# Adaptive-norm attention with query-key norm, then a ternary-weight feed-forward block

A Trainium2 kernel in raw Bass, and a series of changes to it. Each change is traced through the code, then its result is given.

Each engine runs its own in-order `iteration(i)`, which works on five batches at once: `late`, `ffn`, `att`, `qkv` and `pre` are batches i - 2 to i + 2. The PE forms row-maximum products (`group_max`), scores, values, projections and transposes in eight PSUM banks that the stages share; `YT` and `MB` are further names for some of them. ACT applies exp, gelu and squares and writes the high fp16 halves, the DVE writes the low halves, maxima and normalisations, and Pool adds up hidden sums. Semaphores alone order the engines, with thresholds counted over all batches by `nth(b, per, k)`. Bank `T`, and `FB[1]` for the turn `("y", 1)`, are used in numbered turns: `turned` counts the PE's fills and `unturned` the DVE's last reads.

## The inputs

The reference program's inputs, by name, type and shape:

~~~text
x: float32 [16, 256, 512]
cond_2048: float32 [16, 512]
L0_cond_W_emb: float32 [512, 1024]
L0_cond_b_emb: float32 [1024]
L0_cond_g_norm: float32 [512]
L0_cond_W_qkv: float32 [512, 1536]
L0_cond_g_q: float32 [32]
L0_cond_g_k: float32 [32]
L0_cond_W_out: float32 [512, 512]
L0_ffn_w_fc: float32 [2048, 512]
L0_ffn_w_proj: float32 [512, 2048]
~~~

## The kernel

This version passes the check below. Parts that the changes do not touch are left out, as marked.

~~~python
from contextlib import ExitStack
import concourse.bass as bass
from concourse import mybir
F32 = mybir.dt.float32
F16 = mybir.dt.float16
BF16 = mybir.dt.bfloat16
ACT = mybir.ActivationFunctionType
ALU = mybir.AluOpType
AX = mybir.AxisListType.X
P = 128
B, N, D = 16, 256, 512
HEADS = 16
DH = D // HEADS
F = 4 * D
TT = N // P
KT = D // P
FT = F // P
HPG = P // DH
GROUPS = HEADS // HPG
QKV_W = 3 * D
EPS = 1e-6
LOGIT_SCALE = DH ** -0.5
UNITS = FT // 2
VW = DH + 1
MROW = 3 * DH
STACK_ROWS = MROW + 1
ROW_COPIES = 4
LO_Q, HI_Q, HI_K, LO_K = range(4)
V_SCALE = 16.0
WO_SCALE = 16.0
XN_SCALE = 16.0
XQ_SCALE = 16.0
WQ_SCALE = 64.0
QKV_SCALE = XQ_SCALE * WQ_SCALE
Y_SCALE = V_SCALE * WO_SCALE
PIECES = [(0, 0), (0, 1), (1, 0), (1, 1)]
MSX_UNIT, MAX_TURN_UNIT = 2, 4
MAX_BEFORE_LOW = [(8, 9, 10, 11), (12, 13), (14, 15), (), (), (), (), ()]
BEHIND = 2
QKV = [[("qkv", n, k) for k in range(KT)] for n in range(4)]
V = [[("v", t, k) for k in range(KT)] for t in range(TT)]
PROJ0, PROJ1 = [[("proj", t, e) for e in range(UNITS)] for t in range(TT)]
FILLER = [QKV[1][0:2], QKV[1][2:4], PROJ1[0:2], PROJ1[2:4],
          PROJ1[4:5], QKV[2][0:2], QKV[2][2:4], PROJ1[5:6],
          QKV[3][0:2], QKV[3][2:4], PROJ1[6:7], PROJ1[7:8],
          V[0][0:3], PROJ0[0:2], V[0][3:4], []]
END = V[1][0:1] + [HEADS - 2] + V[1][1:2] + [HEADS - 1] + V[1][2:4]
SQUARE_AT = {0: 0, 2: 1, 7: 2, 10: 3}
NORM_AT = {3: 0, 5: 1, 9: 2, 12: 3}
FIRST_FILLER = {0: QKV[1], 1: QKV[2], 2: QKV[3], 5: V[0][0:2], 6: V[0][2:4], 9: V[1][0:2], 10: V[1][2:4]}
FIRST_SQUARE_AT, FIRST_NORM_AT = {0: 0, 1: 1, 4: 2, 6: 3}, {3: 0, 5: 1, 7: 2, 9: 3}
TURN_AT = {4: ("piece", 0), 6: ("heads", 0), 7: ("piece", 1), 8: ("rms", 0), 10: ("heads", 1),
           11: ("piece", 2), 12: ("stats", 0), 13: ("piece", 3), 14: ("heads", 2)}
FOLD_AT, RMS_AT, RS2_AT, STAT_AT, OUT1_AT = 11, 3, 12, 14, 14
HSQ_AT = {1: (0,), 2: (1,), 3: (2,), 4: (3,), 5: (4,), 6: (5,), 8: (6,), 9: (7,)}
SUMS_BEFORE = {0: [("h", n) for n in range(1, 6)], 7: [("h", 6), ("h", 7)] + [("q", n) for n in range(1, 5)],
               10: [("q", n) for n in range(5, 8)]}
SUMS_AFTER_LOW = 5
MAGIC = 1.5 * 2.0 ** 23
WO_AT = {9: "add", 10: "hi", 14: "lo"}
FC_ABS_AT, FC_SUM_AT = {0: 1, 2: 2, 5: 3}, 12
FC_ROUND_UNIT = {0: 0, 1: 1, 2: 2, 3: 3}
PROJ_ABS_UNIT, PROJ_ABS_AT, PROJ_SUM_AT = {4: 0, 5: 1}, {1: 2, 3: 3}, 5
PROJ_ROUND_AT = {7: 0, 9: 1, 11: 2, 13: 3}
FC_AT, PROJ_AT = {1: 0, 2: 1, 5: 2, 6: 3}, {8: 0, 10: 1, 12: 2, 14: 3}
WQ_LOW_UNIT = 2
COLSUM_AT = 1
def place(h):
    return h % HPG * GROUPS + h // HPG
def nth(b, per, k):
    return b * per + k
def tile_no(t):
    return TT - t
def live(b):
    return b is not None and not (isinstance(b, int) and b < 0)
def stages(i):
    if not isinstance(i, int):
        return i - 2, i - 1, i, i + 1, i + 2
    return tuple(b if 0 <= b < B else None for b in range(i - 2, i + 3))
def first(b):
    return isinstance(b, int) and b == 0
def filler(i, h):
    return FIRST_FILLER.get(h, []) if isinstance(i, int) and i < 0 else FILLER[h]
def square_at(b):
    return FIRST_SQUARE_AT if first(b) else SQUARE_AT
def norm_at(b):
    return FIRST_NORM_AT if first(b) else NORM_AT
def turn_uses(i):
    _, ffn, att, qkv, pre = stages(i)
    runs = {"y": ffn, "stats": ffn, "max": att, "heads": att, "piece": qkv, "rms": pre}
    uses = [("y", 0), ("y", 1), ("max", 0)] + [TURN_AT[slot] for slot in sorted(TURN_AT)] + [("heads", 3)]
    return [use for use in uses if runs[use[0]] is not None]
FULL = len(turn_uses(1))
def turn_base(i):
    if isinstance(i, int):
        return sum(len(turn_uses(j)) for j in range(-2, i))
    return (i - 1) * FULL + turn_base(1)
def turn(i, use):
    return turn_base(i) + turn_uses(i if isinstance(i, int) else 1).index(use)
def adaln_ffn_kernel(nc, x, xT, condT, w_emb, b_emb, g_norm, g_qk, w_qkv, w_out, w_fcT, w_projT, out):
    with ExitStack() as ctx:
        def sb(name, shape, dt=F32):
            return ctx.enter_context(nc.sbuf_tensor(name, shape, dt))
        def bank(name):
            return ctx.enter_context(nc.psum_tensor(name, [P, 512], F32))
        def sem(name):
            return ctx.enter_context(nc.semaphore(name))
# ... lines 108 to 191 left out
        QB = [bank("QA"), bank("QB")]
        T = bank("T")
        FB = [bank("F0"), bank("F1")]
        YT = [T, FB[1]]
        SB = [bank("SA"), bank("SB")]
        PV = bank("PV")
        MB = [[FB[1], PV, QB[0], QB[1]]] * 2 + [[SB[0], PV, QB[0], QB[1]]] * 2
# ... lines 199 to 300 left out
        def piece_bank(b, n):
            return SB[n - 2] if first(b) and n >= 2 else QB[n % 2]
        def nothing():
            pass
        C_POOL = 7
# ... lines 306 to 313 left out
            def fc_weights(ks):
                for k in ks:
                    sp.dma_start(ffn_raw[0][k], w_fcT[k * P:(k + 1) * P, :]).then_inc(ld_fc[k], 16)
# ... lines 317 to 380 left out
        def _(pool):
# ... lines 382 to 392 left out
            def first_weights():
                pool.wait_ge(emb_done, 1)
                pool.wait_ge(rqk_r, 4)
                pool.memset(stk[MROW:STACK_ROWS, :, 1, :], 1.0).then_inc(s_ones, 1)
            def iteration(i):
# ... lines 398 to 403 left out
                def add_h(n):
                    pool.wait_ge(gelu_r, nth(ffn, UNITS, n + 1))
                    if n > 1:
                        pool.wait_ge(sumh_r, nth(ffn, UNITS - 1, n - 1))
                    pool.tensor_tensor(acc[:, 0, :], hg[:, 0, :] if n == 1 else acc[:, 0, :], hg[:, n, :], ALU.add
                                       ).then_inc(sumh_r, 1)
                def add_q(n):
                    pool.wait_ge(hsq_r, nth(ffn, UNITS, n + 1))
                    if n > 1:
                        pool.wait_ge(sumq_r, nth(ffn, UNITS - 1, n - 1))
                    pool.tensor_tensor(acc[:, 1, :], hq[:, 0, :] if n == 1 else acc[:, 1, :], hq[:, n, :], ALU.add
                                       ).then_inc(sumq_r, 1)
                if ffn is not None:
# ... lines 417 to 422 left out
                    else:
                        pool.wait_ge(hlo_r, nth(ffn, UNITS, SUMS_AFTER_LOW))
                for h in range(HEADS):
                    if ffn is not None and att is not None:
# ... lines 427 to 444 left out
        def _(pe):
# ... lines 446 to 458 left out
            mm.then_inc(emb_turned, 1)
            def weight_sums(w):
                pe.wait_ge(s_abs, 4 * (w + 1))
                pe.matmul(FB[w][:, 0:4], ones[:, :], parts[:, w, :], start=True, stop=True).then_inc(s_tot, 1)
            def column_sums():
                pe.wait_ge(s_tern, 8)
                pe.wait_ge(gelu_r, UNITS)
                for k in range(FT):
                    mm = pe.matmul(FB[0][:, :], ones16[:, :], proj_t[:, k, :], start=(k == 0), stop=(k == FT - 1))
                mm.then_inc(s_cs, 1)
            def split_mm(dst, x_hi, x_lo, w_hi, w_lo, first, last):
                pe.matmul(dst, x_hi, w_hi, start=first, stop=False)
                pe.matmul(dst, x_hi, w_lo, start=False, stop=False)
                return pe.matmul(dst, x_lo, w_hi, start=False, stop=last)
            def qkv_mm(dst, t, n, k):
                return split_mm(dst, xn_hi[:, k, t * P:(t + 1) * P], xn_lo[:, k, t * P:(t + 1) * P],
                                wq_hi[:, k, n * D:(n + 1) * D], wq_lo[:, k, n * D:(n + 1) * D],
                                k == 0, k == KT - 1)
            def iteration(i):
                late, ffn, att, qkv, pre = stages(i)
                def open_turn(use):
                    before = turn(i, use)
                    if not (isinstance(before, int) and before == 0):
                        pe.wait_ge(unturned, before)
# ... lines 483 to 490 left out
                def second(b, t, e):
                    if e == 0:
                        pe.wait_ge(gelu_r, nth(b, UNITS, UNITS))
                        pe.wait_ge(hlo_r, nth(b, UNITS, UNITS))
                    for k in range(2 * e, 2 * e + 2):
                        col = (k % 2) * N + t * P
                        pe.matmul(FB[t][:, :], hs[:, 0, k // 2, col:col + P], proj_t[:, k, :],
                                  start=(k == 0), stop=False)
                        mm = pe.matmul(FB[t][:, :], hs[:, 1, k // 2, col:col + P], proj_t[:, k, :],
                                       start=False, stop=(k == FT - 1))
                    if e == UNITS - 1:
                        mm.then_inc(proj_done, 1)
                def y_turn(t):
                    pe.wait_ge(xn1_r, nth(ffn, TT, t + 1))
                    if t == 0:
                        open_turn(("y", 0))
                    elif att is not None:
                        pe.wait_ge(max_r, nth(att, HEADS, HPG + 1))
                    else:
                        pe.wait_ge(res_r, nth(ffn - 1, TT, 1))
                    for k in range(KT):
                        mm = pe.transpose(YT[t][:, k * P:(k + 1) * P], xn1[:, t, k * P:(k + 1) * P], ident[:, :])
                    mm.then_inc(turned, 1)
                def group_max(g):
                    if g == 0:
                        pe.wait_ge(qkhi_r, nth(att, 4, 4))
                        pe.wait_ge(vlo_r, nth(att, TT, TT))
                        if live(att - 1):
                            pe.wait_ge(o_r, nth(att - 1, GROUPS, GROUPS))
                        if ffn is not None and live(ffn - 1):
                            pe.wait_ge(res_r, nth(ffn - 1, TT, 1))
                        elif ffn is not None:
                            pe.wait_ge(s_gam, 3)
                    else:
                        pe.wait_ge(max_r, nth(att, HEADS, HPG * g))
                    if g == 2:
                        if ffn is not None:
                            pe.wait_ge(xn1_r, nth(ffn, TT, 1))
                        else:
                            pe.wait_ge(qkn_r, 4)
                    for t in range(TT):
                        for j in range(HPG):
                            rows = slice(DH * j, DH * j + DH)
                            mm = pe.matmul(MB[g][j][:, t * N:(t + 1) * N], qkT[rows, g, HI_Q, t * P:(t + 1) * P],
                                           qkT[rows, g, HI_K, :], start=True, stop=True)
                    mm.then_inc(max_done, 1)
                def scores(h):
                    if h < GROUPS:
                        pe.wait_ge(dma_stk[h], nth(att, 16 * ROW_COPIES, 16 * ROW_COPIES))
                    if h == 0:
                        pe.wait_ge(dma_m, nth(att, 16, 16))
                        if isinstance(att, int) and att == 0:
                            pe.wait_ge(s_ones, 1)
                    if h < 2:
                        pe.wait_ge(max_r, nth(att, HEADS, HEADS))
                    else:
                        pe.wait_ge(plo_r, nth(att, HEADS, h - 1))
                    for t in range(TT):
                        mm = pe.matmul(SB[h % 2][:, t * N:(t + 1) * N], stk[0:STACK_ROWS, place(h), 1, t * P:(t + 1) * P],
                                       stk[0:STACK_ROWS, place(h), 0, :], start=True, stop=True)
                    mm.then_inc(s_done, 1)
# ... lines 552 to 573 left out
                def between(item):
                    kind, n, c = item
                    if kind == "qkv" and qkv is not None:
                        t, w = PIECES[n]
                        if n == 0 and c == 0:
                            pe.wait_ge(xlo_r, nth(qkv, KT, KT))
                        if c == 0:
                            if first(qkv):
                                pe.wait_ge(wq_l, w + 1)
                            elif n >= 2:
                                pe.wait_ge(qkn_r, nth(qkv, 4, n - 1))
                            elif att is not None:
                                pe.wait_ge(max_r, nth(att, HEADS, HEADS))
                        mm = qkv_mm(piece_bank(qkv, n)[:, :], t, w, c)
                        if c == KT - 1:
                            mm.then_inc(qk_done, 1)
                    if kind == "proj" and ffn is not None:
                        if isinstance(ffn, int) and ffn == 0:
                            if n == 1:
                                pe.wait_ge(s_tern, 8)
                            else:
                                pe.wait_ge(s_cs, 2)
                        second(ffn, n, c)
                    if kind == "v" and qkv is not None:
                        value_proj(n, c)
                if ffn is not None:
                    pe.wait_ge(unturned, turn_base(i) - 1)
                    if isinstance(ffn, int) and ffn == 0:
                        pe.wait_ge(wo_h, 2)
                    for t, k in [(0, k) for k in range(KT - 1)] + [(1, 0), (0, KT - 1)] + [(1, k) for k in range(1, KT)]:
# ... lines 604 to 606 left out
                            pe.wait_ge(plo_r, nth(ffn, HEADS, HEADS - 1 + t))
                        if att is not None and (t, k) == (1, 0):
                            group_max(0)
                        mm = split_mm(SB[t][:, :], oT_hi[:, k, t * P:(t + 1) * P], oT_lo[:, k, t * P:(t + 1) * P],
                                      wo_hi[:, k, :], wo_lo[:, k, :], k == 0, k == KT - 1)
                        if k == KT - 1:
                            mm.then_inc(y_done, 1)
                elif att is not None:
                    group_max(0)
                if att is not None:
                    group_max(1)
                if late is not None:
                    second(late, 0, 2)
                    second(late, 0, 3)
                if ffn is not None:
                    y_turn(0)
                if late is not None:
                    second(late, 0, 4)
                if ffn is not None:
                    y_turn(1)
                if late is not None:
                    second(late, 0, 5)
                    second(late, 0, 6)
                    second(late, 0, 7)
                if att is not None:
                    group_max(2)
                for n in range(UNITS):
                    if ffn is not None:
                        if n == 0:
                            pe.wait_ge(unturned, turn(i, ("y", 1)) + 1)
                        if n >= 2:
                            pe.wait_ge(gelu_r, nth(ffn, UNITS, n - 1))
                        elif late is not None:
                            pe.wait_ge(res_r, nth(late, TT, n + 1))
                        for m in range(2):
                            dst = FB[(n + 1) % 2][:, m * N:(m + 1) * N]
                            for k in range(KT):
                                w = fc_t[:, k, (2 * n + m) * P:(2 * n + m + 1) * P]
                                pe.matmul(dst, w, yT_hi[:, k, :], start=(k == 0), stop=False)
                                mm = pe.matmul(dst, w, yT_lo[:, k, :], start=False, stop=(k == KT - 1))
                        mm.then_inc(fc_done, 1)
                    if att is not None and n == 1:
                        group_max(3)
                    if n == MAX_TURN_UNIT and att is not None:
                        pe.wait_ge(max_r, nth(att, HEADS, HEADS))
                        open_turn(("max", 0))
                        for t in range(TT):
                            mm = pe.transpose(T[0:HEADS, t * P:(t + 1) * P], rowmax[:, t, :], ident[:, :])
                        mm.then_inc(turned, 1)
                for item in QKV[0]:
                    between(item)
                for h in range(HEADS):
                    if att is not None:
                        scores(h)
                    if isinstance(i, int) and i == 0 and h == PROJ_SUM_AT:
                        weight_sums(1)
                    if isinstance(i, int) and i == 1 and h == COLSUM_AT:
                        column_sums()
                    if isinstance(i, int) and i == -1 and h == FC_SUM_AT:
                        weight_sums(0)
                    for item in filler(i, h):
                        between(item)
                    if att is not None and h >= BEHIND:
                        values(h - BEHIND)
                    kind, n = TURN_AT.get(h, (None, 0))
                    if kind == "piece" and qkv is not None:
                        pe.wait_ge(qkn_r, nth(qkv, 4, n + 1))
                        open_turn(("piece", n))
                        for k in range(KT):
                            mm = pe.transpose(T[:, k * P:(k + 1) * P], qkn[:, n % 2, k * P:(k + 1) * P], ident[:, :])
                        mm.then_inc(turned, 1)
                    if kind == "rms" and pre is not None:
                        pe.wait_ge(rx_r, nth(pre, 1, 1))
                        open_turn(("rms", 0))
# ... lines 681 to 683 left out
                        mm.then_inc(turned, 1)
                    if kind == "heads" and att is not None:
                        heads_turn(n)
                    if kind == "stats" and ffn is not None:
                        pe.wait_ge(fold_r, nth(ffn, 1, 1))
                        open_turn(("stats", 0))
# ... lines 690 to 694 left out
                for item in END:
                    if isinstance(item, tuple):
                        if not first(qkv):
                            between(item)
# ... lines 699 to 704 left out
        def _(act):
            def qkv_weights():
                for w in range(3):
                    act.wait_ge(ld_wq[w], 16)
                    act.activation(wq_hi[:, :, w * D:(w + 1) * D], wq_raw[w].rearrange("p (k n) -> p k n", k=KT),
                                   ACT.Identity, scale=WQ_SCALE).then_inc(wq_h, 1)
            def magnitudes(w, k):
                act.wait_ge((ld_fc, ld_proj)[w][k], 16)
                if w or k:
                    act.wait_ge(s_abs, 4 * w + k)
                act.activation(acc[:, :, :].rearrange("p s n -> p (s n)").bitcast(BF16), ffn_raw[w][k], ACT.Abs,
                               accum_out=parts[:, w, k:k + 1]).then_inc(s_abs, 1)
            def rounded(w, k):
                act.wait_ge(s_thr, 2 * (w + 1))
                act.wait_ge(s_abs, 4 * w + 4)
                act.activation(ffn_raw[w][k], ffn_raw[w][k], ACT.Identity, bias=magic[:, 0:1],
                               scale=inv[:, w:w + 1]).then_inc(s_round, 1)
            def iteration(i):
# ... lines 723 to 736 left out
                if ffn is not None:
                    for t in range(TT):
                        act.wait_ge(turned, turn(i, ("y", t)) + 1)
                        if live(ffn - 1) and t == 0:
                            act.wait_ge(fc_done, nth(ffn - 1, UNITS, UNITS))
                        act.activation(yT_hi[:, :, t * P:(t + 1) * P], YT[t][:, :].rearrange("p (k n) -> p k n", k=KT),
                                       ACT.Copy).then_inc(yhi_r, 1)
# ... lines 744 to 752 left out
                if ffn is not None:
                    act.preload_act_table(ACT.Gelu)
                if isinstance(i, int) and i == -1:
                    magnitudes(0, 0)
                for n in range(UNITS):
                    if isinstance(i, int) and i == 0 and n in FC_ROUND_UNIT:
                        rounded(0, FC_ROUND_UNIT[n])
                    if isinstance(i, int) and i == 0 and n in PROJ_ABS_UNIT:
                        magnitudes(1, PROJ_ABS_UNIT[n])
                    if ffn is not None:
                        act.wait_ge(fc_done, nth(ffn, UNITS, n + 1))
                        if live(ffn - 1) and n == 0:
                            act.wait_ge(hlo_r, nth(ffn - 1, UNITS, UNITS))
                            act.wait_ge(sumh_r, nth(ffn - 1, UNITS - 1, UNITS - 1))
                        act.activation(hg[:, n, :], FB[(n + 1) % 2][:, :], ACT.Gelu, scale=g_fc16[:, 0:1]
                                       ).then_inc(gelu_r, 1)
                        act.wait_ge(gelu_r, nth(ffn, UNITS, n + 1))
                        if live(ffn - 1) and n == 0:
                            act.wait_ge(proj_done, nth(ffn - 1, TT, TT))
                        act.activation(hs[:, 0, n, :], hg[:, n, :], ACT.Identity, scale=g_inv[:, 0:1]
                                       ).then_inc(hhi_r, 1)
                        if att is None:
                            square_hidden(ffn, n)
                for h in range(HEADS):
                    if isinstance(i, int) and i == -1 and WO_AT.get(h) == "hi":
                        act.wait_ge(wo_i, KT)
                        act.activation(wo_hi[:, :, :].rearrange("p k n -> p (k n)"), wo_raw, ACT.Identity,
                                       scale=WO_SCALE).then_inc(wo_h, 1)
                    if att is not None:
                        act.wait_ge(s_done, nth(att, HEADS, h + 1))
                        src = SB[h % 2][:, :]
                        act.activation(src, src, ACT.Exp, scale=LOGIT_SCALE).then_inc(p32_r, 1)
                        if h > BEHIND:
                            act.wait_ge(pv_done, nth(att, HEADS, h - BEHIND))
                        elif live(att - 1):
                            act.wait_ge(pv_done, nth(att - 1, HEADS, HEADS))
                        act.wait_ge(p32_r, nth(att, HEADS, h + 1))
                        act.activation(p_hi[:, h % (BEHIND + 1), :, :].rearrange("p k n -> p (k n)"), src, ACT.Copy
                                       ).then_inc(phi_r, 1)
                        if ffn is not None:
                            for n in HSQ_AT.get(h, ()):
                                square_hidden(ffn, n)
                    if isinstance(i, int) and i == 0 and h in PROJ_ABS_AT:
                        magnitudes(1, PROJ_ABS_AT[h])
                    if isinstance(i, int) and i == 0 and h in PROJ_ROUND_AT:
                        rounded(1, PROJ_ROUND_AT[h])
                    if qkv is not None and h in square_at(qkv):
# ... lines 800 to 803 left out
                        act.activation(sq[:, n % 2, :, 0:DH],
                                       piece_bank(qkv, n)[:, :].rearrange("p (h d) -> p h d", h=HEADS),
                                       ACT.Square, scale=DH ** -0.5).then_inc(qsq_r, 1)
                    if isinstance(i, int) and i == -1 and h in FC_ABS_AT:
                        magnitudes(0, FC_ABS_AT[h])
                    kind, n = TURN_AT.get(h, (None, 0))
                    if kind == "piece" and qkv is not None:
                        t, w = PIECES[n]
                        act.wait_ge(turned, turn(i, ("piece", n)) + 1)
# ... lines 813 to 823 left out
                if qkv is not None:
                    value_hi(qkv, 1)
            def square_hidden(b, n):
                if live(b - 1) and n == 0:
                    act.wait_ge(sumq_r, nth(b - 1, UNITS - 1, UNITS - 1))
                act.activation(hq[:, n, :], hg[:, n, :], ACT.Square).then_inc(hsq_r, 1)
            def value_hi(b, t):
                act.wait_ge(vproj_done, nth(b, TT, t + 1))
                if live(b - 1):
                    act.wait_ge(pv_done, nth(b - 1, HEADS, HEADS))
                act.activation(v_hi[:, t, :, 0:DH], QB[t][:, :].rearrange("p (h d) -> p h d", h=HEADS),
                               ACT.Copy, scale=V_SCALE / QKV_SCALE).then_inc(vhi_r, 1)
            def heads_hi(i, att, g):
                act.wait_ge(turned, turn(i, ("heads", g)) + 1)
                if live(att - 1) and g == 0:
                    act.wait_ge(y_done, nth(att - 1, TT, TT))
                act.activation(oT_hi[:, g, :], T[:, 0:N], ACT.Copy).then_inc(ohi_r, 1)
# ... lines 841 to 843 left out
        def _(dve):
# ... lines 845 to 859 left out
            def wq_low(w):
                dve.wait_ge(wq_h, w + 1)
                dve.scalar_tensor_tensor(wq_lo[:, :, w * D:(w + 1) * D], wq_raw[w].rearrange("p (k n) -> p k n", k=KT),
                                         WQ_SCALE, wq_hi[:, :, w * D:(w + 1) * D], ALU.mult, ALU.subtract
                                         ).then_inc(wq_l, 1)
            wq_low(0)
            def ternary(w, k):
                dst = fc_t[:, k, :] if w == 0 else proj_t[:, 4 * k:4 * k + 4, :].rearrange("p k n -> p (k n)")
                dve.wait_ge(s_round, 4 * w + k + 1)
                dve.tensor_scalar(dst, ffn_raw[w][k], MAGIC, 1.0, ALU.subtract, ALU.min).then_inc(s_cut, 1)
                dve.wait_ge(s_cut, 4 * w + k + 1)
                dve.tensor_scalar(dst, dst, -1.0, None, ALU.max).then_inc(s_tern, 1)
# ... lines 872 to 899 left out
            def last_weights():
                dve.wait_ge(s_gam, 7)
            def input_lo(b, k):
                if k == 0:
                    dve.wait_ge(cur_s_r, nth(b, 1, 1))
                dve.wait_ge(xhi_r, nth(b, KT, k + 1))
                dve.scalar_tensor_tensor(xn_lo[:, k, :], u[:, k, :], cur_s[:, k:k + 1], xn_hi[:, k, :],
                                         ALU.add, ALU.subtract).then_inc(xlo_r, 1)
            def value_lo(b, t):
                dve.wait_ge(vhi_r, nth(b, TT, t + 1))
                dve.scalar_tensor_tensor(v_lo[:, t, :, :], QB[t][:, :].rearrange("p (h d) -> p h d", h=HEADS),
                                         V_SCALE / QKV_SCALE, v_hi[:, t, :, 0:DH], ALU.mult, ALU.subtract).then_inc(vlo_r, 1)
            def row_max(att, k):
# ... lines 913 to 916 left out
                dve.tensor_reduce(rowmax[:, :, col:col + 1].rearrange("p t o -> p (t o)"),
                                  MB[g][j][:, :].rearrange("p (t n) -> p t n", t=TT), AX, ALU.max
                                  ).then_inc(max_r, 1)
            def norm_stats(b, t):
                dve.wait_ge(y_done, nth(b, TT, t + 1))
                dve.bn_stats(bn[:, t, :], SB[t][:, :]).then_inc(bn_r, 1)
                dve.wait_ge(c_pool, C_POOL)
                dve.wait_ge(bn_r, nth(b, TT, t + 1))
                dve.bn_aggr(mv[:, t, :], bn[:, t, :]).then_inc(mv_r, 1)
                dve.wait_ge(mv_r, nth(b, TT, t + 1))
                dve.tensor_scalar(var1[:, t:t + 1], mv[:, t, 1:2], 1.0 / XN_SCALE ** 2,
                                  EPS * (Y_SCALE / XN_SCALE) ** 2, ALU.mult, ALU.add).then_inc(var1_r, 1)
            def norm_bias(b, t):
                dve.wait_ge(rs1_r, nth(b, TT, t + 1))
                dve.scalar_tensor_tensor(nb1[:, t:t + 1], mv[:, t, 0:1], -1.0, rs1[:, t:t + 1],
                                         ALU.mult, ALU.mult).then_inc(nb1_r, 1)
            def y_lo(i, b, t):
                half_y = slice(t * P, (t + 1) * P)
                dve.wait_ge(yhi_r, nth(b, TT, t + 1))
                dve.tensor_tensor(yT_lo[:, :, half_y], YT[t][:, :].rearrange("p (k n) -> p k n", k=KT),
                                  yT_hi[:, :, half_y], ALU.subtract).then_inc(unturned, 1)
            def heads_out(att, g):
                dve.wait_ge(pv_done, nth(att, HEADS, HPG * (g + 1)))
                pv = PV[:, 0:TT * HPG * VW].rearrange("p (t j w) -> p t j w", t=TT, j=HPG)
                if g or live(att - 1):
                    dve.wait_ge(o_r, nth(att, GROUPS, g) if g else nth(att - 1, GROUPS, GROUPS))
                dve.reciprocal(rden[:, :, :], pv[:, :, :, DH]).then_inc(rden_r, 1)
                dve.wait_ge(rden_r, nth(att, GROUPS, g + 1))
                dve.tensor_tensor(o_sb[:, g % 2, :, :].rearrange("p t (j d) -> p t j d", j=HPG), pv[:, :, :, 0:DH],
                                  rden[:, :, :].unsqueeze(3).to_broadcast([P, TT, HPG, DH]), ALU.mult
                                  ).then_inc(o_r, 1)
            def heads_lo(att, g):
                dve.wait_ge(ohi_r, nth(att, GROUPS, g + 1))
                dve.tensor_tensor(oT_lo[:, g, :], T[:, 0:N], oT_hi[:, g, :], ALU.subtract).then_inc(unturned, 1)
            def result(b, t):
                dve.wait_ge(proj_done, nth(b, TT, tile_no(t)))
                if t:
                    dve.wait_ge(c_r, nth(b, 2, 2))
                if t == 0 or live(b - 1):
                    dve.wait_ge(out_r, nth(b, TT, 1) if t == 0 else nth(b - 1, TT, TT))
                dve.scalar_tensor_tensor(res[:, :], colsum[:, :], c1[:, t:t + 1], FB[t][:, :],
                                         ALU.mult, ALU.subtract).then_inc(res_r, 1)
            def residual(b, t):
                dve.wait_ge(res_r, nth(b, TT, tile_no(t)))
                if t:
                    dve.wait_ge(ld_xres, nth(b, 16, 16))
                dve.scalar_tensor_tensor(xres[:, t, :], res[:, :], c2[:, t:t + 1], xres[:, t, :],
                                         ALU.mult, ALU.add).then_inc(out_r, 1)
            def iteration(i):
# ... lines 966 to 971 left out
                if pre is not None:
                    if live(pre - 1):
                        dve.wait_ge(unturned, turn(i - 1, ("rms", 0)) + 1)
                    dve.tensor_scalar(cur_a[:, :], mod_a[:, :, bass.ds(pre, 1)].rearrange("p k o -> p (k o)"),
                                      XQ_SCALE, None, ALU.mult).then_inc(cur_a_r, 1)
                def maxes(ks):
                    if att is not None:
                        for k in ks:
                            row_max(att, k)
                maxes((0, 1))
                if ffn is not None:
                    norm_stats(ffn, 0)
                maxes((2,))
                if ffn is not None:
                    norm_bias(ffn, 0)
                maxes((3,))
                if ffn is not None:
                    norm_stats(ffn, 1)
                maxes((4,))
                if ffn is not None:
                    norm_bias(ffn, 1)
                maxes((5,))
                if ffn is not None:
                    y_lo(i, ffn, 0)
                maxes((6, 7))
                if ffn is not None:
                    y_lo(i, ffn, 1)
                if qkv is not None:
                    for k in range(KT):
                        input_lo(qkv, k)
                if late is not None:
                    result(late, 0)
                for n in range(UNITS):
                    if isinstance(i, int) and i == -1 and n == WQ_LOW_UNIT:
                        wq_low(1)
                        wq_low(2)
                    maxes(MAX_BEFORE_LOW[n])
                    if n == MAX_TURN_UNIT and att is not None:
                        dve.wait_ge(turned, turn(i, ("max", 0)) + 1)
                        if live(att - 1):
                            dve.wait_ge(dma_m, nth(att - 1, 16, 16))
                        dve.tensor_scalar(mrow[0:HEADS, :], T[0:HEADS, 0:N], -1.0, None, ALU.mult
                                          ).then_inc(unturned, 1)
                    if ffn is not None:
                        dve.wait_ge(hhi_r, nth(ffn, UNITS, n + 1))
                        dve.scalar_tensor_tensor(hs[:, 1, n, :], hg[:, n, :], g_inv[:, 0:1], hs[:, 0, n, :],
                                                 ALU.mult, ALU.subtract).then_inc(hlo_r, 1)
                    if n == MSX_UNIT and pre is not None:
                        dve.wait_ge(ssx_r, nth(pre, TT, TT))
                        dve.tensor_scalar(msx[:, :], ssx[:, :], 1.0 / D, EPS, ALU.mult, ALU.add).then_inc(msx_r, 1)
                if late is not None:
                    residual(late, 0)
                for h in range(HEADS):
                    if att is not None:
                        dve.wait_ge(phi_r, nth(att, HEADS, h + 1))
                        if h > BEHIND or live(att - 1):
                            dve.wait_ge(pv_done, nth(att, HEADS, h - BEHIND) if h > BEHIND else
                                        nth(att - 1, HEADS, HEADS))
                        dve.tensor_tensor(p_lo[:, h % (BEHIND + 1), :, :],
                                          SB[h % 2][:, :].rearrange("p (k n) -> p k n", k=TT),
                                          p_hi[:, h % (BEHIND + 1), :, :], ALU.subtract).then_inc(plo_r, 1)
                    if isinstance(i, int) and i == -1 and h in WO_AT:
                        out_weights(WO_AT[h])
                    if isinstance(i, int) and i == -1 and h == FC_SUM_AT:
                        magnitude(0)
                    if isinstance(i, int) and i == 0 and h in FC_AT:
                        ternary(0, FC_AT[h])
                    if isinstance(i, int) and i == 0 and h == PROJ_SUM_AT:
                        proj_magnitude()
                    if isinstance(i, int) and i == 0 and h in PROJ_AT:
                        ternary(1, PROJ_AT[h])
                    if isinstance(i, int) and i == 1 and h == COLSUM_AT:
                        dve.wait_ge(s_cs, 1)
                        dve.tensor_copy(colsum[:, :], FB[0][:, :]).then_inc(s_cs, 1)
                        dve.wait_ge(s_cs, 2)
                    if att is not None and h % HPG == BEHIND - 1 and h > HPG:
                        heads_out(att, h // HPG - 1)
                    if qkv is not None and h in square_at(qkv):
                        n = square_at(qkv)[h]
                        dve.wait_ge(qsq_r, nth(qkv, 4, n + 1))
                        if n >= 2 or live(qkv - 1):
                            dve.wait_ge(rqk_r, nth(qkv, 4, n - 1) if n >= 2 else nth(qkv - 1, 4, 3 + n))
                        dve.tensor_reduce(ssq[:, n % 2, :], sq[:, n % 2, :, :], AX, ALU.add).then_inc(ssq_r, 1)
                    if qkv is not None and h in norm_at(qkv):
                        n = norm_at(qkv)[h]
                        dve.wait_ge(rqk_r, nth(qkv, 4, n + 1))
                        dve.tensor_tensor(qkn[:, n % 2, :].rearrange("p (h d) -> p h d", h=HEADS),
                                          piece_bank(qkv, n)[:, :].rearrange("p (h d) -> p h d", h=HEADS),
                                          rqk[:, n % 2, :].unsqueeze(2).to_broadcast([P, HEADS, DH]), ALU.mult
                                          ).then_inc(qkn_r, 1)
                    kind, n = TURN_AT.get(h, (None, 0))
                    if kind == "piece" and qkv is not None:
                        t, w = PIECES[n]
                        dve.wait_ge(qkhi_r, nth(qkv, 4, n + 1))
# ... lines 1066 to 1070 left out
                        else:
                            dve.tensor_tensor(lo, src, hi, ALU.subtract).then_inc(unturned, 1)
                    if kind == "rms" and pre is not None:
                        dve.wait_ge(turned, turn(i, ("rms", 0)) + 1)
                        dve.wait_ge(cur_a_r, nth(pre, 1, 1))
                        dve.wait_ge(ld_xT, nth(pre, 16, 16))
                        for k in range(KT):
                            dve.scalar_tensor_tensor(u[:, k, :], xT_sb[:, k, :], cur_a[:, k:k + 1], T[:, 0:N],
                                                     ALU.mult, ALU.mult).then_inc(u_r if k < KT - 1 else unturned, 1)
                    if kind == "heads" and att is not None:
                        heads_lo(att, n)
                    if kind == "stats" and ffn is not None:
                        dve.wait_ge(turned, turn(i, ("stats", 0)) + 1)
                        if live(ffn - 1):
                            dve.wait_ge(c_r, nth(ffn - 1, 2, 2))
                        dve.tensor_scalar(st[:, :, :].rearrange("p s t -> p (s t)"), T[:, 0:2 * TT], 1.0 / F, None,
                                          ALU.mult).then_inc(unturned, 1)
                        dve.wait_ge(unturned, turn(i, ("stats", 0)) + 1)
                        dve.tensor_tensor(st2[:, :], st[:, 0, :], st[:, 0, :], ALU.mult).then_inc(st2_r, 1)
                        dve.wait_ge(st2_r, nth(ffn, 1, 1))
                        dve.scalar_tensor_tensor(var2[:, :], st[:, 1, :], EPS, st2[:, :], ALU.add, ALU.subtract
                                                 ).then_inc(var2_r, 1)
                    if h == FOLD_AT and ffn is not None:
                        dve.wait_ge(sumh_r, nth(ffn, UNITS - 1, UNITS - 1))
                        dve.wait_ge(sumq_r, nth(ffn, UNITS - 1, UNITS - 1))
                        dve.tensor_tensor(accf[:, :, :], acc[:, :, 0:N], acc[:, :, N:2 * N], ALU.add
                                          ).then_inc(fold_r, 1)
                    if h == STAT_AT and ffn is not None:
                        dve.wait_ge(rs2_r, nth(ffn, 1, 1))
                        dve.tensor_scalar(c1[:, :], st[:, 0, :], g_inv[:, 0:1], None, ALU.mult).then_inc(c_r, 1)
                        dve.tensor_scalar(c2[:, :], rs2[:, :], g_both[:, 0:1], None, ALU.mult).then_inc(c_r, 1)
                    if h == OUT1_AT and ffn is not None:
                        result(ffn, 1)
                        residual(ffn, 1)
                if att is not None:
                    heads_out(att, GROUPS - 1)
                if qkv is not None:
                    value_lo(qkv, 0)
                if att is not None:
                    heads_lo(att, GROUPS - 1)
                if qkv is not None:
                    value_lo(qkv, 1)
            run(dve, iteration, nothing, nothing, last_weights)
def kernel(x, cond_2048, L0_cond_W_emb, L0_cond_b_emb, L0_cond_g_norm, L0_cond_W_qkv, L0_cond_g_q, L0_cond_g_k,
           L0_cond_W_out, L0_ffn_w_fc, L0_ffn_w_proj):
    import numpy as np
# ... lines 1117 to 1119 left out
    def columns(v):
        return np.asarray(v).reshape(-1, P).T
    inputs = {
# ... lines 1123 to 1128 left out
        "g_qk": np.stack([np.tile(np.asarray(g), HPG) for g in (L0_cond_g_q, L0_cond_g_k)], axis=1),
# ... lines 1130 to 1136 left out
    args = [nc.dram_tensor(k, a.shape, mybir.dt.from_np(a.dtype), kind="ExternalInput").ap()
            for k, a in arrays.items()]
    out = nc.dram_tensor("out", (B, N, D), F32, kind="ExternalOutput").ap()
# ... lines 1140 to 1143 left out
~~~

## The check

Each version is built for the chip and then run in the instruction-level simulator with its race detector on. The run must end, and the outputs must be finite and agree with the reference within bounds. A version can fail by a data race (a PSUM bank conflict among them), a semaphore race, a deadlock, NaN or inf, wrong values, a read of memory that it has not written, or a refusal by the build. The simulator fills memory that was never written with NaN and refuses most reads of bytes that still belong to an earlier tile.

## Change 1, to the kernel above

~~~diff
--- before.py
+++ after.py
@@ -35,7 +35,8 @@
 Y_SCALE = V_SCALE * WO_SCALE
 PIECES = [(0, 0), (0, 1), (1, 0), (1, 1)]
 MSX_UNIT, MAX_TURN_UNIT = 2, 4
-MAX_BEFORE_LOW = [(8, 9, 10, 11), (12, 13), (14, 15), (), (), (), (), ()]
+MAX_BEFORE_LOW = [(8, 9, 10, 11), (), (12, 13), (14, 15), (), (), (), ()]
+INPUT_LOW_UNIT = 1
 BEHIND = 2
 QKV = [[("qkv", n, k) for k in range(KT)] for n in range(4)]
 V = [[("v", t, k) for k in range(KT)] for t in range(TT)]
@@ -51,11 +52,12 @@
 FIRST_SQUARE_AT, FIRST_NORM_AT = {0: 0, 1: 1, 4: 2, 6: 3}, {3: 0, 5: 1, 7: 2, 9: 3}
 TURN_AT = {4: ("piece", 0), 6: ("heads", 0), 7: ("piece", 1), 8: ("rms", 0), 10: ("heads", 1),
            11: ("piece", 2), 12: ("stats", 0), 13: ("piece", 3), 14: ("heads", 2)}
-FOLD_AT, RMS_AT, RS2_AT, STAT_AT, OUT1_AT = 11, 3, 12, 14, 14
-HSQ_AT = {1: (0,), 2: (1,), 3: (2,), 4: (3,), 5: (4,), 6: (5,), 8: (6,), 9: (7,)}
-SUMS_BEFORE = {0: [("h", n) for n in range(1, 6)], 7: [("h", 6), ("h", 7)] + [("q", n) for n in range(1, 5)],
+FOLD_AT, RMS_AT, RS2_AT, STAT_AT, OUT1_AT = 11, 3, 12, 14, 15
+HSQ_UNIT = {2: 0, 4: 1, 6: 2}
+HSQ_AT = {2: (3,), 4: (4,), 5: (5,), 8: (6,), 9: (7,)}
+SUMS_BEFORE = {0: [("h", n) for n in range(1, UNITS)], 7: [("q", n) for n in range(1, 5)],
                10: [("q", n) for n in range(5, 8)]}
-SUMS_AFTER_LOW = 5
+SUMS_AFTER_LOW = 3
 MAGIC = 1.5 * 2.0 ** 23
 WO_AT = {9: "add", 10: "hi", 14: "lo"}
 FC_ABS_AT, FC_SUM_AT = {0: 1, 2: 2, 5: 3}, 12
@@ -613,13 +615,13 @@
                             mm.then_inc(y_done, 1)
                 elif att is not None:
                     group_max(0)
-                if att is not None:
-                    group_max(1)
                 if late is not None:
                     second(late, 0, 2)
                     second(late, 0, 3)
                 if ffn is not None:
                     y_turn(0)
+                if att is not None:
+                    group_max(1)
                 if late is not None:
                     second(late, 0, 4)
                 if ffn is not None:
@@ -645,7 +647,7 @@
                                 pe.matmul(dst, w, yT_hi[:, k, :], start=(k == 0), stop=False)
                                 mm = pe.matmul(dst, w, yT_lo[:, k, :], start=False, stop=(k == KT - 1))
                         mm.then_inc(fc_done, 1)
-                    if att is not None and n == 1:
+                    if att is not None and n == 2:
                         group_max(3)
                     if n == MAX_TURN_UNIT and att is not None:
                         pe.wait_ge(max_r, nth(att, HEADS, HEADS))
@@ -773,6 +775,8 @@
                                        ).then_inc(hhi_r, 1)
                         if att is None:
                             square_hidden(ffn, n)
+                        elif n in HSQ_UNIT:
+                            square_hidden(ffn, HSQ_UNIT[n])
                 for h in range(HEADS):
                     if isinstance(i, int) and i == -1 and WO_AT.get(h) == "hi":
                         act.wait_ge(wo_i, KT)
@@ -1022,6 +1026,8 @@
                 if late is not None:
                     residual(late, 0)
                 for h in range(HEADS):
+                    if att is not None and h % HPG == BEHIND - 1 and h > HPG:
+                        heads_out(att, h // HPG - 1)
                     if att is not None:
                         dve.wait_ge(phi_r, nth(att, HEADS, h + 1))
                         if h > BEHIND or live(att - 1):
@@ -1044,8 +1050,9 @@
                         dve.wait_ge(s_cs, 1)
                         dve.tensor_copy(colsum[:, :], FB[0][:, :]).then_inc(s_cs, 1)
                         dve.wait_ge(s_cs, 2)
-                    if att is not None and h % HPG == BEHIND - 1 and h > HPG:
-                        heads_out(att, h // HPG - 1)
+                    kind, n = TURN_AT.get(h, (None, 0))
+                    if kind == "heads" and att is not None:
+                        heads_lo(att, n)
                     if qkv is not None and h in square_at(qkv):
                         n = square_at(qkv)[h]
                         dve.wait_ge(qsq_r, nth(qkv, 4, n + 1))
@@ -1077,8 +1084,6 @@
                         for k in range(KT):
                             dve.scalar_tensor_tensor(u[:, k, :], xT_sb[:, k, :], cur_a[:, k:k + 1], T[:, 0:N],
                                                      ALU.mult, ALU.mult).then_inc(u_r if k < KT - 1 else unturned, 1)
-                    if kind == "heads" and att is not None:
-                        heads_lo(att, n)
                     if kind == "stats" and ffn is not None:
                         dve.wait_ge(turned, turn(i, ("stats", 0)) + 1)
                         if live(ffn - 1):
@@ -1101,9 +1106,10 @@
                         dve.tensor_scalar(c2[:, :], rs2[:, :], g_both[:, 0:1], None, ALU.mult).then_inc(c_r, 1)
                     if h == OUT1_AT and ffn is not None:
                         result(ffn, 1)
-                        residual(ffn, 1)
                 if att is not None:
                     heads_out(att, GROUPS - 1)
+                if ffn is not None:
+                    residual(ffn, 1)
                 if qkv is not None:
                     value_lo(qkv, 0)
                 if att is not None:
~~~

On the PE group_max(1) and group_max(3) move later; hidden squares, Pool sums, heads_out, heads_lo, result and residual are rescheduled. Two things are to be checked: whether y_turn(0) can get xn1_r without any row_max that needs group_max(1), and whether the pv_done and ohi_r awaited by the earlier heads_out and heads_lo can rise without DVE work that now follows them.

On the DVE only k = 0, 1 and 2 precede `norm_bias(ffn, 0)`. They belong to group 0, whose products the PE issues at `(t, k) == (1, 0)` of the output projection. Tile 0's `nb1_r` thus needs `group_max(0)` and no later group, and `y_turn(0)` can get its one `xn1_r`. `group_max(1)` then asks for `max_r` at 4, given by `maxes((3,))`, and `y_turn(1)`, which refills `FB[1]`, still follows and asks for 5. `group_max(3)` follows unit 2, and the DVE asks for k = 12 only before its own unit 2.

`heads_out` at h = 5, 9 and 13 needs `values(3)`, `values(7)` and `values(11)`. Each is issued behind a `scores(h)` that asks for `plo_r` at h - 1, the p_lo of head h - 2, so p_lo of head h may follow. `heads_lo` runs at h = 6, 10 and 14; the one `square_at` or `norm_at` step it overtakes is piece 3's `ssq` at h = 10. `heads_hi` waits for `turned` of the heads turn, and piece 3 is transposed only at h = 13. Three squares in units and five in heads give all eight `hsq_r`. `result(ffn, 1)` at h = 15 still precedes `residual(ffn, 1)`, and no printed PE wait of this iteration asks for its `res_r`.

Verdict: it passes the check.

Result: the version passed the check.

## Change 2, to the kernel above

~~~diff
--- before.py
+++ after.py
@@ -35,7 +35,8 @@
 Y_SCALE = V_SCALE * WO_SCALE
 PIECES = [(0, 0), (0, 1), (1, 0), (1, 1)]
 MSX_UNIT, MAX_TURN_UNIT = 2, 4
-MAX_BEFORE_LOW = [(8, 9, 10, 11), (12, 13), (14, 15), (), (), (), (), ()]
+MAX_BEFORE_LOW = [(8, 9, 10, 11), (), (12, 13), (14, 15), (), (), (), ()]
+INPUT_LOW_UNIT = 1
 BEHIND = 2
 QKV = [[("qkv", n, k) for k in range(KT)] for n in range(4)]
 V = [[("v", t, k) for k in range(KT)] for t in range(TT)]
@@ -645,7 +646,7 @@
                                 pe.matmul(dst, w, yT_hi[:, k, :], start=(k == 0), stop=False)
                                 mm = pe.matmul(dst, w, yT_lo[:, k, :], start=False, stop=(k == KT - 1))
                         mm.then_inc(fc_done, 1)
-                    if att is not None and n == 1:
+                    if att is not None and n == 2:
                         group_max(3)
                     if n == MAX_TURN_UNIT and att is not None:
                         pe.wait_ge(max_r, nth(att, HEADS, HEADS))
@@ -1022,6 +1023,8 @@
                 if late is not None:
                     residual(late, 0)
                 for h in range(HEADS):
+                    if att is not None and h % HPG == BEHIND - 1 and h > HPG:
+                        heads_out(att, h // HPG - 1)
                     if att is not None:
                         dve.wait_ge(phi_r, nth(att, HEADS, h + 1))
                         if h > BEHIND or live(att - 1):
@@ -1044,8 +1047,9 @@
                         dve.wait_ge(s_cs, 1)
                         dve.tensor_copy(colsum[:, :], FB[0][:, :]).then_inc(s_cs, 1)
                         dve.wait_ge(s_cs, 2)
-                    if att is not None and h % HPG == BEHIND - 1 and h > HPG:
-                        heads_out(att, h // HPG - 1)
+                    kind, n = TURN_AT.get(h, (None, 0))
+                    if kind == "heads" and att is not None:
+                        heads_lo(att, n)
                     if qkv is not None and h in square_at(qkv):
                         n = square_at(qkv)[h]
                         dve.wait_ge(qsq_r, nth(qkv, 4, n + 1))
@@ -1077,8 +1081,6 @@
                         for k in range(KT):
                             dve.scalar_tensor_tensor(u[:, k, :], xT_sb[:, k, :], cur_a[:, k:k + 1], T[:, 0:N],
                                                      ALU.mult, ALU.mult).then_inc(u_r if k < KT - 1 else unturned, 1)
-                    if kind == "heads" and att is not None:
-                        heads_lo(att, n)
                     if kind == "stats" and ffn is not None:
                         dve.wait_ge(turned, turn(i, ("stats", 0)) + 1)
                         if live(ffn - 1):
@@ -1101,9 +1103,10 @@
                         dve.tensor_scalar(c2[:, :], rs2[:, :], g_both[:, 0:1], None, ALU.mult).then_inc(c_r, 1)
                     if h == OUT1_AT and ffn is not None:
                         result(ffn, 1)
-                        residual(ffn, 1)
                 if att is not None:
                     heads_out(att, GROUPS - 1)
+                if ffn is not None:
+                    residual(ffn, 1)
                 if qkv is not None:
                     value_lo(qkv, 0)
                 if att is not None:
~~~

The last row maxima and group_max(3) move one unit later, heads_out and heads_lo move earlier in the DVE's head loop, and residual(ffn, 1) moves after the last heads_out. Two things are to be checked: whether max_r reaches all HEADS before the PE's turn at MAX_TURN_UNIT without a circular wait, and whether pv_done can reach heads_out's threshold before p_lo of head h.

The DVE now takes k = 8 to 11 before unit 0's low half, k = 12 and 13 before unit 2's, and k = 14 and 15 before unit 3's. `group_max(3)` asks for `max_r` at 12 and follows the PE's unit 2, which asks only for `gelu_r` at 1. After k = 13 the DVE waits for `hhi_r` at 3; that rests on `fc_done` at 3, raised ahead of `group_max(3)`. Then k = 14 and 15 bring `max_r` to 16. Units 3 and 4 on the PE ask for `gelu_r` at 2 and 3, which ACT produces from `fc_done`, so no wait at the turn points back.

At h = 5, 9 and 13 `heads_out` asks for `pv_done` at 4, 8 and 12. `values(h - BEHIND)` supplies the last count behind `scores(h)`, which asks for p_lo of head h - 2 only. In iteration 0 `weight_sums(1)` stands between them at h = 5; its eighth `s_abs` comes from ACT's h = 3. The old call is gone, so `o_r` still rises once a group. `heads_lo` at h = 6, 10 and 14 overtakes one step, piece 3's `ssq` at h = 10, which `heads_hi` does not ask for. `residual(ffn, 1)` follows `result(ffn, 1)`, which raises its `res_r`.

Verdict: it passes the check.

Result: the version passed the check.

## Change 3, on top of change 1

~~~diff
--- before.py
+++ after.py
@@ -988,21 +988,17 @@
                 maxes((2,))
                 if ffn is not None:
                     norm_bias(ffn, 0)
+                    norm_stats(ffn, 1)
                 maxes((3,))
                 if ffn is not None:
-                    norm_stats(ffn, 1)
-                maxes((4,))
-                if ffn is not None:
                     norm_bias(ffn, 1)
-                maxes((5,))
+                maxes((4, 5))
                 if ffn is not None:
                     y_lo(i, ffn, 0)
-                maxes((6, 7))
+                maxes((6,))
                 if ffn is not None:
                     y_lo(i, ffn, 1)
-                if qkv is not None:
-                    for k in range(KT):
-                        input_lo(qkv, k)
+                maxes((7,))
                 if late is not None:
                     result(late, 0)
                 for n in range(UNITS):
@@ -1010,6 +1006,9 @@
                         wq_low(1)
                         wq_low(2)
                     maxes(MAX_BEFORE_LOW[n])
+                    if n == INPUT_LOW_UNIT and qkv is not None:
+                        for k in range(KT):
+                            input_lo(qkv, k)
                     if n == MAX_TURN_UNIT and att is not None:
                         dve.wait_ge(turned, turn(i, ("max", 0)) + 1)
                         if live(att - 1):
~~~

The DVE's maxima, norm statistics and y_lo calls are reordered, and input_lo moves into the unit loop at INPUT_LOW_UNIT. Two things are to be checked: whether y_lo(i, ffn, 1) can get yhi_r while row_max of k = 7 is still to be issued, and whether nothing that the DVE awaits before its new input_lo calls depends on xlo_r.

On the PE `y_turn(1)` stands behind `group_max(1)` and ahead of `group_max(2)`. It asks for `xn1_r` at 2 and `max_r` at `HPG + 1`, 5. The DVE issues `norm_bias(ffn, 1)` and then `maxes((4, 5))` before either `y_lo`, so tile 1's statistics and the read of `FB[1]` for k = 4 are both available. ACT's second `yhi_r` then follows `turned`, and `y_lo(i, ffn, 1)` passes with seven maxima taken. k = 7 brings `max_r` to 8, which `group_max(2)` asks for later. The earlier `norm_stats(ffn, 1)` needs `y_done` at 2, whose matmuls the PE issues ahead of `group_max(1)`.

`xlo_r` is awaited by the PE at `if n == 0 and c == 0`, in `QKV[0]`, after all eight units. Ahead of the new calls the DVE needs groups 1 and 2, `proj_done` for `result(late, 0)`, and `hhi_r` at 1. On the PE these come from `group_max(1)`, `group_max(2)`, `second(late, 0, 7)` and unit 0, all issued before `QKV[0]`. `xhi_r` was awaited still earlier in the version it starts from. The printed code rewrites `u` only in the rms turn, which the PE reaches after its `xlo_r` wait.

Verdict: it passes the check.

Result: the version passed the check.

## Change 4, to the kernel above

~~~diff
--- before.py
+++ after.py
@@ -645,7 +645,7 @@
                                 pe.matmul(dst, w, yT_hi[:, k, :], start=(k == 0), stop=False)
                                 mm = pe.matmul(dst, w, yT_lo[:, k, :], start=False, stop=(k == KT - 1))
                         mm.then_inc(fc_done, 1)
-                    if att is not None and n == 1:
+                    if att is not None and n == 2:
                         group_max(3)
                     if n == MAX_TURN_UNIT and att is not None:
                         pe.wait_ge(max_r, nth(att, HEADS, HEADS))
~~~

On the PE group_max(3) moves from after unit 1 to after unit 2 of the first FFN product, while MAX_BEFORE_LOW stays as printed. Two things are to be checked: whether the PE can finish unit 2 while the DVE waits at unit 1 in row_max of k = 12, and whether max_r can reach all HEADS before the PE's transposes of rowmax at MAX_TURN_UNIT.

Unit 2 on the PE asks for `gelu_r` at n - 1, which is 1. ACT's gelu of unit 0 asks for `fc_done` at 1 and, beyond that, only for `hlo_r` and `sumh_r` of the batch before. The PE's unit 1, where `late` is live, asks for `res_r` at 2, which `result(late, 0)` raises ahead of the DVE's unit loop. So no count of this batch's `hlo_r` stands between the PE and the end of unit 2. The DVE may wait at unit 1 for the fourth `max_done`; by then k = 8 to 11 are taken, and `max_r` at 12 is what `group_max(3)` asks for.

With group 3 written, the DVE takes k = 12 and 13, then unit 1's low half, which asks for `hhi_r` at 2 and so for `fc_done` at 2, raised before. k = 14 and 15 follow, and `max_r` reaches 16. The PE's units 3 and 4 ask for `gelu_r` at 2 and 3, both from ACT on `fc_done` of units already issued. The wait for all `HEADS` ahead of the `rowmax` transposes is met.

Verdict: it passes the check.

Result: the version passed the check.

## Change 5, on top of change 4

~~~diff
--- before.py
+++ after.py
@@ -620,6 +620,8 @@
                     second(late, 0, 3)
                 if ffn is not None:
                     y_turn(0)
+                if att is not None:
+                    group_max(1)
                 if late is not None:
                     second(late, 0, 4)
                 if ffn is not None:
@@ -653,13 +655,13 @@
                         for t in range(TT):
                             mm = pe.transpose(T[0:HEADS, t * P:(t + 1) * P], rowmax[:, t, :], ident[:, :])
                         mm.then_inc(turned, 1)
+                        if isinstance(i, int) and i == 0:
+                            weight_sums(1)
                 for item in QKV[0]:
                     between(item)
                 for h in range(HEADS):
                     if att is not None:
                         scores(h)
-                    if isinstance(i, int) and i == 0 and h == PROJ_SUM_AT:
-                        weight_sums(1)
                     if isinstance(i, int) and i == 1 and h == COLSUM_AT:
                         column_sums()
                     if isinstance(i, int) and i == -1 and h == FC_SUM_AT:
~~~

A group_max(1) call is added after y_turn(0), the earlier call staying, and weight_sums(1) moves from the head loop to the max turn at MAX_TURN_UNIT. Two things are to be checked: whether max_done rises once per group and no bank of MB[1] is rewritten while still needed, and whether s_abs can reach 8 before the PE issues any scores of that iteration.

In iteration 0 `ffn` and `late` are None, so on the PE the added `group_max(1)` follows the first one directly. Each call ends in `mm.then_inc(max_done, 1)`, which makes five increments a batch. `MB[1]` begins with `FB[1]`, and for g = 1 the only wait is `max_r` at `HPG * g`, 4, already met for the first call. `max_done` at 2 must release k = 4 to 7, because `group_max(2)` in turn asks for `max_r` at 8. The DVE therefore reduces `FB[1]` for k = 4 while the second call writes it. Nothing orders these two accesses of one PSUM bank over the same partitions: a data race.

`weight_sums(1)` asks for `s_abs` at 8. ACT has given 4 for `w_fcT` and gives two more at units 4 and 5; the last two stand at its heads 1 and 3, behind exps that wait for `s_done`. The PE now issues `scores(0)` only after that wait, so the count stays at 6: the PE waits for ACT and ACT for the PE. This second fault lies at unit 4, and the race comes first, at the start of the iteration.

Verdict: it fails with a data race.

Result: the version failed with a data race.

~~~text
PsumBankConflict: PSUM bank conflict (core 0): DVE READ(F1) and the earlier PE WRITE(F1) both use PSUM bank 4, partitions 0-31, and nothing orders them: the earlier instruction is PE instruction #130 and engine DVE is only synchronized with PE instructions through #125. Two engines may not access one 2048-byte PSUM bank within the same 32-partition quadrant at the same time, reads included and whether or not their bytes overlap (here partitions 0-127 on PE and 0-127 on DVE): the bank is one single-ported RAM per partition and the hardware does not arbitrate. On trn2 the NEFF runs to completion and NRT reports TRAINIUM_NC_ERROR_TYPE_PSUM_COLLISION (NRT_EXEC_COMPLETED_WITH_ERR, code 1004), a colliding read can return corrupted data and a colliding Activation or DVE write is mostly dropped; measured for every pairing of a PE write, an Activation read or write and a DVE read or write in one block, clean across quadrants and across banks. Order the two with a semaphore wait, or put them on different banks. (neuron-cc's scheduler fences such pairs, in a pass concourse does not run; Tile serializes the accesses to each PSUM bank.)
[cut]
~~~

## Change 6, on top of change 3

~~~diff
--- before.py
+++ after.py
@@ -1083,6 +1083,8 @@
                         for k in range(KT):
                             dve.scalar_tensor_tensor(u[:, k, :], xT_sb[:, k, :], cur_a[:, k:k + 1], T[:, 0:N],
                                                      ALU.mult, ALU.mult).then_inc(u_r if k < KT - 1 else unturned, 1)
+                    if kind == "heads" and att is not None:
+                        heads_lo(att, n)
                     if kind == "stats" and ffn is not None:
                         dve.wait_ge(turned, turn(i, ("stats", 0)) + 1)
                         if live(ffn - 1):
@@ -1105,10 +1107,9 @@
                         dve.tensor_scalar(c2[:, :], rs2[:, :], g_both[:, 0:1], None, ALU.mult).then_inc(c_r, 1)
                     if h == OUT1_AT and ffn is not None:
                         result(ffn, 1)
+                        residual(ffn, 1)
                 if att is not None:
                     heads_out(att, GROUPS - 1)
-                if ffn is not None:
-                    residual(ffn, 1)
                 if qkv is not None:
                     value_lo(qkv, 0)
                 if att is not None:
~~~

A heads_lo call is put back after the rms turn in the DVE's head loop, the earlier one staying, and residual(ffn, 1) returns to directly after result(ffn, 1). Two things are to be checked: whether unturned rises exactly once per turn of T, after that turn's last read, and whether residual's waits on res_r and ld_xres can be met before the last heads_out.

`heads_lo(att, g)` waits for `ohi_r`, subtracts from `T` into `oT_lo[:, g, :]` and raises `unturned`. At h = 6 of iteration 0 `kind` is "heads", and 6 is in neither `SQUARE_AT` nor `NORM_AT`, so the two calls stand next to each other. The second asks again for `ohi_r` at 1, already met, and writes the same `oT_lo` with no wait on the first. The Trainium skill's page "VectorE: DVE Perf Modes" says that the gap between DVE instructions is no data-visibility fence, so the two writes are unordered: a data race.

While `T` is unchanged, the two writes put down equal bytes. A second fault goes further: the first call's `unturned` already lets `open_turn(("piece", 1))` refill `T` while the second call reads it, and every later count is too high. It is met later, since that turn belongs to the PE's h = 7.

`residual(ffn, 1)` needs `res_r`, raised by `result(ffn, 1)` just ahead, and `ld_xres`, which the kernel above also awaits before the last `heads_out`. That place holds.

Verdict: it fails with a data race.

Result: the version failed with a data race.

~~~text
RaceCondition: Single-core race (core 0)
WRITE(oT_lo) without proper synchronization with prior op WRITE(oT_lo) which is DVE instruction #109, but this WRITE is only synchronized with DVE instructions through #107.
Prior Instruction I-6528 : DVE TensorTensor wait:S[ohi_r]>=1 out=[dt.float16@oT_lo_set:[[1024, 128], [1, 256]]] in=[dt.float32@T_set:[[512, 128], [1, 256]], dt.float16@oT_hi_set:[[1024, 128], [1, 256]]] op=AluOpType.subtract  update:S[unturned]++1
Current Instruction I-6530 : DVE TensorTensor wait:S[ohi_r]>=1 out=[dt.float16@oT_lo_set:[[1024, 128], [1, 256]]] in=[dt.float32@T_set:[[512, 128], [1, 256]], dt.float16@oT_hi_set:[[1024, 128], [1, 256]]] op=AluOpType.subtract  update:S[unturned]++1
~~~
